# A change to a kernel

A Trainium2 kernel in raw Bass. Each change is traced through the code before it is run; then its result is given, and at the end why.

## The inputs

The reference program's inputs, by name, type and shape:

~~~text
x: float32 [64, 64, 1024]
itok_B_78_3631: int32 [64]
itok_B_0_7: int32 [64]
itok_B_2182_4065: int32 [64]
_lenS: int32 [64]
L0_cond_log_dt: float32 [64]
L0_cond_C: float32 [64, 64, 2]
L0_cond_log_A_real: float32 [64, 64]
L0_cond_A_imag: float32 [64, 64]
L0_cond_D: float32 [64]
L1_cond_W_sess: float32 [8, 64, 128]
L1_cond_b_sess: float32 [8, 128]
L1_cond_W2: float32 [128, 64]
L1_cond_b2: float32 [64]
~~~

## The kernel

This version passes the check below. Parts that the changes do not touch are left out, as marked.

~~~python
import math
from contextlib import ExitStack
import concourse.bass as bass
from concourse import mybir
# ... lines 5 to 10 stand in the diff
N = 64
HID, SESS = 128, 8
P = 128
CH = T // P
# ... lines 15 to 28 stand in the diff
    eng.wait_ge(sem, value)
def build_program(nc, x, len1, sid, len2, chans, log_dt, cc, log_a, a_imag, dskip, w_sess, b_sess, w2, b2, out):
    kr = nc.dram_tensor("kr", (C, KPAD), F32, kind="Internal").ap()
    x_rows = x.rearrange("b c t -> (b c) t")
    out_rows = out.rearrange("b c t -> (b c) t")
    toeplitz = bass.AP(kr.tensor, 0, [[KPAD, C], [1, P], [1, T]])
    ctx = ExitStack()
    early = ExitStack()
    late = ExitStack()
    with ctx:
        def sb(name, shape, dt=F32, where=ctx):
            return where.enter_context(nc.sbuf_tensor(name, shape, dt))
# ... lines 41 to 101 stand in the diff
        wbl = sb("wbl", [P, 2, 2, HID], F32R)
# ... lines 103 to 138 stand in the diff
        conv_done = sem("conv_done")
        y_done = sem("y_done")
        xn_loaded = [sem(f"xn_loaded{n}") for n in range(2)]
        ys_loaded = [sem(f"ys_loaded{n}") for n in range(2)]
        wg_loaded = [sem(f"wg_loaded{n}") for n in range(2)]
        wb_zero = sem("wb_zero")
        wbh_done = sem("wbh_done")
        wbl_done = sem("wbl_done")
        t2_done = sem("t2_done")
        xc_done = sem("xc_done")
        xch_done = sem("xch_done")
# ... lines 150 to 155 left out
        out_done = sem("out_done")
        stored = [sem(f"stored{n}") for n in range(2)]
        block = ctx.enter_context(nc.Block())
        STEPS = 2 * PAIRS
        def steps_of(eng, step):
            for k in (2, 3):
                step(-1, k)
            for k in range(4):
                step(0, k)
            with eng.Fori(1, STEPS // 4 - 1) as i:
                for k in range(4):
# ... lines 167 to 226 stand in the diff
                sp.dma_start(ys[:, m % 2, :, :].rearrange("p i n -> p (i n)"),
                             y[:, bass.ds(q, 1), :, :, :].rearrange("p q i b c -> p (q i b c)")
                             ).then_inc(ys_loaded[m % 2], 16)
                need(sp, xc_done, i * 4 + (2 * m - 2))
                sp.dma_start(xin[:, m % 2, :], x_rows[bass.ds(i * (2 * P) + m * P, P), :]
# ... lines 232 to 238 stand in the diff
                sp.wait_ge(out_done, i * 4 + (2 * m + 2))
                sp.dma_start(out_rows[bass.ds(i * (2 * P) + m * P, P), :], z[:, m % 2, :]
# ... lines 241 to 246 stand in the diff
                for m in range(2):
                    if not isinstance(i, int) or 2 * i + m + 2 < PAIRS:
                        load_pair(i, m + 2)
                    if not isinstance(i, int) or 2 * i + m > 0:
                        store_pair(i - (1 - m), 1 - m)
            moves2(0)
            with sp.Fori(1, PAIRS // 2 - 1) as i:
                moves2(i)
            moves2(PAIRS // 2 - 1)
            store_pair(PAIRS // 2 - 1, 1)
            for n in range(2):
                sp.wait_ge(stored[n], 16 * (PAIRS // 2))
        @block.gpsimd
        def _(pool):
            nc.gpsimd.memset(dplace[:], 0.0)
            nc.gpsimd.memset(zrow[:], 0.0).then_inc(d_zero, 1)
            nc.gpsimd.memset(ones[:], 1.0).then_inc(ident_done, 1)
            pool.wait_ge(ident_done, 1)
            nc.gpsimd.affine_select(out=ident[:], in_=ones[:], compare_op=ALU.is_equal, fill=0.0, base=0,
                                    pattern=[[-1, P]], channel_multiplier=1).then_inc(ident_done, 1)
            nc.gpsimd.iota(exps_i[:, 0, :], pattern=[[-1, RAD]], base=RAD - 1, channel_multiplier=0).then_inc(iota_done, 1)
            nc.gpsimd.iota(exps_i[:, 1, :], pattern=[[-RAD, RAD]], base=RAD * (RAD - 1),
                           channel_multiplier=0).then_inc(iota_done, 1)
            nc.gpsimd.iota(time_i[:], pattern=[[P, CH]], base=P - 1, channel_multiplier=-1).then_inc(iota_done, 1)
            nc.gpsimd.iota(row_i[:], pattern=[[1, T]], base=0, channel_multiplier=0).then_inc(iota_done, 1)
            for n in range(2):
                pool.wait_ge(iota_done, 4 + n)
                nc.gpsimd.iota(chan_i[n * C:(n + 1) * C, :], pattern=[[0, 1]], base=0,
# ... lines 275 to 280 stand in the diff
                pool.wait_ge(z_done, i * 4 + (k + 1))
                half = slice((k % 2) * HALF, (k % 2 + 1) * HALF)
                m = (k // 2) % 2
                nc.gpsimd.tensor_tensor(z[:, m, half], z[:, m, half], xc[:, m, half], ALU.add).then_inc(out_done, 1)
            for k in range(4):
                step(0, k)
            with pool.Fori(1, STEPS // 4 - 1) as i:
                for k in range(4):
                    step(i, k)
            for k in range(4):
# ... lines 291 to 333 stand in the diff
                need(act, mm1_done, i * 4 + (2 * m - 2))
                q = i * 2 + m
                for b in range(2):
                    part = slice(b * C, (b + 1) * C)
                    nc.scalar.activation(wbh[part, m % 2, b, :], wg[part, m % 2, :], ACT.Copy,
                                         scale=cmask[part, bass.ds(q, 1)]).then_inc(wbh_done, 1)
            act.wait_ge(wb_zero, 4)
            def step(i, k):
                if isinstance(i, int) and 4 * i + k == -2:
                    split_sess(0, 0)
                if exists(i, k) and k % 2 == 0 and exists(i, k + 2):
                    split_sess(i, k // 2 + 1)
                if exists(i, k + 2):
                    act.wait_ge(xc_done, i * 4 + (k + 3))
                    need(act, mm1_done, i * 4 + (k + 1))
                    m = ((k + 2) // 2) % 2
                    half = slice((k % 2) * HALF, (k % 2 + 1) * HALF)
                    nc.scalar.copy(xch[:, k % 2, :], xc[:, m, half]).then_inc(xch_done, 1)
                if exists(i, k + 1):
                    n = (k + 1) % 2
                    act.wait_ge(tables_done, 1)
                    act.wait_ge(mm1_done, i * 4 + (k + 2))
                    need(act, mm2_done, i * 4 + k)
                    for b in range(2):
                        col = i * 4 + (2 * ((k + 1) // 2) + b)
                        nc.scalar.activation(hid[:, n, b, :], ps_h[:, n, b, :], ACT.Gelu,
                                             bias=bias_t[:, bass.ds(col, 1)]).then_inc(hid_done, 1)
            steps_of(act, step)
        @block.vector
        def _(dve):
            steps = [0]
            def link(ins):
# ... lines 366 to 373 stand in the diff
                nc.vector.memset(phase[part, 1:2], v + 0.25)
# ... lines 375 to 384 stand in the diff
            link(TS(s[10], s[2], 0.5, 0.25, ALU.mult, ALU.add))
            TS(s[9], s[10], MAGIC, -MAGIC, ALU.add, ALU.add)
            link(TS(s[8], s[8], -MAGIC, None, ALU.add))
            STT(s[3], s[2], 0.5, s[8], ALU.mult, ALU.subtract)
            TT(s[4], s[10], s[9], ALU.subtract).then_inc(red_half, 1)
            TT(s[11], s[0], s[0], ALU.mult)
            link(TT(s[12], ai[:], ai[:], ALU.mult))
            link(TT(s[11], s[11], s[12], ALU.add))
            link(nc.vector.reciprocal(s[11], s[11]))
            dve.wait_ge(sin_half, 2)
            link(TS(s[12], s[5], -1.0, 1.0, ALU.mult, ALU.add))
            link(nc.vector.reciprocal(s[12], s[12]))
            STT(s[13], s[5], 2.0, s[12], ALU.mult, ALU.mult)
            STT(s[14], s[6], 2.0, s[6], ALU.mult, ALU.mult)
            link(STT(s[15], s[6], 2.0, s[7], ALU.mult, ALU.mult))
            TS(s[12], s[14], -1.0, 1.0, ALU.mult, ALU.add)
            link(STT(s[16], s[13], 1.0, s[15], ALU.add, ALU.mult))
            link(TT(s[12], s[13], s[12], ALU.mult))
            link(TT(s[12], s[12], s[14], ALU.subtract))
            TT(s[13], c_re, s[12], ALU.mult)
            TT(s[14], c_im, s[16], ALU.mult)
            TT(s[15], c_re, s[16], ALU.mult)
            link(TT(s[17], c_im, s[12], ALU.mult))
            TT(s[13], s[13], s[14], ALU.subtract)
            link(TT(s[15], s[15], s[17], ALU.add))
            TT(s[12], s[13], s[0], ALU.mult)
            TT(s[14], s[15], ai[:], ALU.mult)
            TT(s[16], s[13], ai[:], ALU.mult)
            link(TT(s[17], s[15], s[0], ALU.mult))
            TT(s[14], s[14], s[12], ALU.subtract)
            link(TT(s[16], s[16], s[17], ALU.add))
            for n in range(2):
                part = slice(n * N, (n + 1) * N)
                sign = 1.0 - 2.0 * n
                nc.vector.tensor_copy(stack[:, 0, part], s[2])
                nc.vector.tensor_copy(stack[:, 1, part], s[1])
                STT(stack[:, 2, part], s[14], 2.0 * sign, s[11], ALU.mult, ALU.mult)
                STT(stack[:, 3, part], s[16], -2.0 * sign, s[11], ALU.mult, ALU.mult).then_inc(stack_done, 1)
# ... lines 423 to 494 stand in the diff
                nc.vector.tensor_tensor(
# ... lines 496 to 518 stand in the diff
            def split_sess(i, m):
                dve.wait_ge(wbh_done, i * 4 + (2 * m + 2))
                q = i * 2 + m
                for b in range(2):
                    part = slice(b * C, (b + 1) * C)
                    last = nc.vector.scalar_tensor_tensor(
                        wbl[part, m % 2, b, :], wg[part, m % 2, :], cmask[part, bass.ds(q, 1)],
                        wbh[part, m % 2, b, :], ALU.mult, ALU.subtract)
                last.then_inc(wbl_done, 1)
            def step(i, k):
                hf = k % 2
                half = slice(hf * HALF, (hf + 1) * HALF)
                if exists(i, k + 2):
# ... lines 532 to 535 left out
                    need(dve, out_done, i * 4 + (k - 1))
                    nc.vector.tensor_tensor(
                        xc[:, m, half].rearrange("p (i t) -> p i t", t=P),
                        ps_t[:, hf, :].rearrange("p (i t) -> p i t", t=P)[:, :, ::-1],
                        xin[:, m, half].rearrange("p (i t) -> p i t", t=P), ALU.add).then_inc(xc_done, 1)
                if isinstance(i, int) and 4 * i + k == -2:
# ... lines 542 to 544 left out
                if exists(i, k):
                    need(dve, z_done, i * 4 + (k - 1))
                    q = i * 2 + k // 2
                    nc.vector.tensor_scalar(tmask[:, hf, :], row_t[:, half], len2_p[:, bass.ds(q, 1)], None,
                                            ALU.is_lt).then_inc(tmask_done, 1)
                if exists(i, k + 2):
                    m = ((k + 2) // 2) % 2
                    dve.wait_ge(xch_done, i * 4 + (k + 3))
                    nc.vector.tensor_tensor(xcl[:, hf, :], xc[:, m, half], xch[:, hf, :],
                                            ALU.subtract).then_inc(xcl_done, 1)
                if exists(i, k):
# ... lines 556 to 558 left out
                    if hf == 0:
                        need(dve, stored[m], i * 16 + 0)
                    nc.vector.scalar_tensor_tensor(z[:, m, half], ps_y[:, hf, :], b2_col[:], tmask[:, hf, :],
                                                   ALU.add, ALU.mult).then_inc(z_done, 1)
            dve.wait_ge(in_late, 64)
            steps_of(dve, step)
        @block.tensor
        def _(pe):
            def transpose_x(i, m):
                pe.wait_ge(x_loaded[m % 2], i * 32 + (32 * (m // 2) + 32))
                need(pe, xl_done, i * 2 + m)
                for j in range(CH):
# ... lines 571 to 618 stand in the diff
                if exists(i, k + 2):
                    hf, m = k % 2, ((k + 2) // 2) % 2
                    if hf == 0:
                        pe.wait_ge(ys_loaded[m], i * 16 + (16 * ((k + 2) // 4) + 16))
                    need(pe, xc_done, i * 4 + (k + 1))
                    for j in range(4):
                        last = nc.tensor.transpose(ps_t[:, hf, j * P:(j + 1) * P], ys[:, m, 4 * hf + j, :], ident[:])
                    last.then_inc(t2_done, 1)
                if exists(i, k + 1):
                    hf, m = (k + 1) % 2, ((k + 1) // 2) % 2
                    pe.wait_ge(xcl_done, i * 4 + (k + 2))
                    pe.wait_ge(wbl_done, i * 2 + ((k + 1) // 2 + 1))
                    need(pe, hid_done, i * 8 + 2 * k)
                    for b in range(2):
                        for t, (w, v) in enumerate(((wbh, xch), (wbh, xcl), (wbl, xch))):
                            last = nc.tensor.matmul(ps_h[:, hf, b, :], w[:, m, b, :], v[:, hf, :],
                                                    start=(t == 0), stop=(t == 2))
                    last.then_inc(mm1_done, 1)
                if exists(i, k):
                    hf = k % 2
                    pe.wait_ge(hid_done, i * 8 + (2 * k + 2))
                    need(pe, z_done, i * 4 + (k - 1))
                    for b in range(2):
                        last = nc.tensor.matmul(ps_y[b * C:(b + 1) * C, hf, :], w2_s[:], hid[:, hf, b, :],
                                                start=True, stop=True)
                    last.then_inc(mm2_done, 1)
            steps_of(pe, step)
_INS = ["x", "itok_B_78_3631", "itok_B_0_7", "itok_B_2182_4065", "_lenS", "L0_cond_log_dt", "L0_cond_C",
        "L0_cond_log_A_real", "L0_cond_A_imag", "L0_cond_D", "L1_cond_W_sess", "L1_cond_b_sess", "L1_cond_W2",
        "L1_cond_b2"]
def kernel(**inputs):
# ... lines 650 to 656 stand in the diff
        arrays[f"in_{name}"] = a
        args.append(nc.dram_tensor(f"in_{name}", a.shape, mybir.dt.from_np(a.dtype), kind="ExternalInput").ap())
    args.append(nc.dram_tensor("out_0", (B, C, T), F32, kind="ExternalOutput").ap())
    x, len1, sid, len2, chans, log_dt, cc, log_a, a_imag, dskip, w_sess, b_sess, w2, b2, out = args
    build_program(nc, x, len1, sid, len2, chans, log_dt, cc, log_a, a_imag, dskip, w_sess, b_sess, w2, b2, out)
    r = run_bass_kernel_spmd(nc, [arrays], core_ids=[0])
    return r.results[0]["out_0"]
~~~

## The check

Each version is built for the chip and then run in the instruction-level simulator with its race detector on. The run must end, and the outputs must be finite and agree with the reference within bounds. A version can fail by a data race, a semaphore race, a deadlock, NaN or inf, wrong values, a read of memory that it has not written, or a refusal by the build. The simulator fills memory that was never written with NaN and refuses most reads of bytes that still belong to an earlier tile. The race detector takes semaphore waits and drains, with what follows from them, as order. Queue order serves between TensorE's matmuls and transposes, except in the row-tile case below; on another engine it does not order a compute instruction's write after an earlier compute instruction's read, whatever the distance. It also counts as data races, when nothing orders them, two engines on one PSUM bank and 32-partition quadrant, reads included; two matmuls from different row tiles of one tiling mode into one bank and quadrant; and two Pool instructions in which different Q7 cores both read or both write the same 16 partitions, the cores being counted from each operand's start partition. A wait on an engine's compute instruction covers its earlier compute instructions. Most reads of SBUF or PSUM bytes last written under another tensor's name are refused, padding included.

## Change 1, to the kernel above

~~~diff
--- before.py
+++ after.py
@@ -5,6 +5,7 @@
 F32 = mybir.dt.float32
 F32R = mybir.dt.float32r
 I32 = mybir.dt.int32
+F16 = mybir.dt.float16
 ALU = mybir.AluOpType
 ACT = mybir.ActivationFunctionType
 B, C, T = 64, 64, 1024
@@ -15,14 +16,18 @@
 PAIRS = C // 2
 HALF = T // 2
 RAD = 32
-LAG0 = 3
+FAR = 5
+NEAR0 = T - P * FAR
+WSLOTS = 4
 KPAD = T + P
 QUAD = 4
-GROUPS = 4
-GC = C // GROUPS
+BODIES = C // QUAD
+AHEAD = 2
 MAGIC = 1.5 * 2.0 ** 23
 TURN = 6.283185
 INV_TURN = 1.0 / (2.0 * math.pi)
+LN2_HI = 0.693359375
+LN2_LO = math.log(2.0) - LN2_HI
 def need(eng, sem, value):
     if isinstance(value, int) and value <= 0:
         return
@@ -41,61 +46,64 @@
         def sem(name):
             return ctx.enter_context(nc.semaphore(name))
         ident = sb("ident", [P, P])
-        ones = sb("ones", [P, P])
-        time_i = sb("time_i", [P, CH], I32)
-        time_rev = sb("time_rev", [P, CH])
         mask1 = sb("mask1", [P, CH, B])
-        row_i = sb("row_i", [P, T], I32)
-        row_t = sb("row_t", [P, T])
-        chan_i = sb("chan_i", [P, 1], I32)
-        chan_of = sb("chan_of", [P, 1])
-        ints = sb("ints", [P, 4, B], I32)
-        ints_f = sb("ints_f", [P, 4, B])
+        row_t = sb("row_t", [P, T], F16)
+        sids = sb("sids", [1, B], I32)
         len2_p = sb("len2_p", [P, PAIRS])
         cmask = sb("cmask", [P, PAIRS])
-        sess_i = sb("sess_i", [SESS, 1], I32)
-        sess_of = sb("sess_of", [SESS, 1])
-        onehot = sb("onehot", [SESS, B])
-        bs = sb("bs", [SESS, HID])
         bias_t = sb("bias_t", [P, B])
         w2_s = sb("w2_s", [HID, C])
         b2_col = sb("b2_col", [P, 1])
         xin = sb("xin", [P, 2, T])
+        ones = sb("ones", [P, P], where=early)
+        row_i = sb("row_i", [P, T], I32, where=early)
+        time_i = sb("time_i", [P, CH], I32, where=early)
+        time_rev = sb("time_rev", [P, CH], where=early)
+        chan_i = sb("chan_i", [P, 1], I32, where=early)
+        chan_of = sb("chan_of", [P, 1], where=early)
+        ints = sb("ints", [P, 4, B], I32, where=early)
+        ints_f = sb("ints_f", [P, 4, B], where=early)
+        sess_i = sb("sess_i", [SESS, 1], I32, where=early)
+        sess_of = sb("sess_of", [SESS, 1], where=early)
+        onehot = sb("onehot", [SESS, B], where=early)
+        bs = sb("bs", [SESS, HID], where=early)
         la = sb("la", [C, N], where=early)
         ai = sb("ai", [C, N], where=early)
         ccs = sb("ccs", [C, N, 2], where=early)
         ld = sb("ld", [C, 1], where=early)
+        power = sb("power", [C, 1], I32, where=early)
+        tiny = sb("tiny", [C, 4], where=early)
         dt_c = sb("dt_c", [C, 1], where=early)
-        small = sb("small", [C, 20, N], where=early)
+        small = sb("small", [C, 18, N], where=early)
         stack = sb("stack", [C, 4, P], where=early)
-        par = sb("par", [P, 4, C], where=early)
         exps_i = sb("exps_i", [P, 2, RAD], I32, where=early)
-        exps = sb("exps", [P, 2, RAD], where=early)
-        phase = sb("phase", [P, 4], where=early)
-        mag1 = sb("mag1", [P, C, RAD], where=early)
-        mag2 = sb("mag2", [P, C, RAD], where=early)
-        turns = sb("turns", [P, 2, GC, RAD], where=early)
-        nearest = sb("nearest", [P, 3, GC, RAD], where=early)
-        wave = sb("wave", [P, 3, GC, RAD], where=early)
-        e1 = sb("e1", [P, 2, GC, RAD], where=early)
-        e2 = sb("e2", [P, 2, GC, RAD], where=early)
-        dplace = sb("dplace", [P, C // QUAD, RAD], where=early)
-        krow = sb("krow", [P, GROUPS, GC // QUAD, RAD], where=early)
         zrow = sb("zrow", [C, P], where=early)
         early.close()
         y = sb("y", [P, PAIRS, CH, 2, C])
-        wf = sb("wf", [P, 2, T], where=late)
-        wh = sb("wh", [P, 2, T], F32R, where=late)
-        wl = sb("wl", [P, 2, T], F32R, where=late)
-        xh = sb("xh", [P, 2, 2, LAG0 + CH, B], F32R, where=late)
-        xl = sb("xl", [P, 2, 2, LAG0 + CH, B], F32R, where=late)
+        par = sb("par", [P, 4, C], where=late)
+        exps = sb("exps", [P, 2, RAD], where=late)
+        phase = sb("phase", [P, 4], where=late)
+        mag = sb("mag", [P, 2, C, RAD], where=late)
+        turns = sb("turns", [P, 2, QUAD, RAD], where=late)
+        nearest = sb("nearest", [P, 3, QUAD, RAD], where=late)
+        wave = sb("wave", [P, 3, QUAD, RAD], where=late)
+        e1 = sb("e1", [P, QUAD, RAD], where=late)
+        e2 = sb("e2", [P, QUAD, RAD], where=late)
+        dplace = sb("dplace", [P, BODIES, RAD], where=late)
+        krow = sb("krow", [P, RAD], where=late)
+        wf = sb("wf", [P, WSLOTS, T], where=late)
+        wh = sb("wh", [P, 2, T - NEAR0], F32R, where=late)
+        wl = sb("wl", [P, 2, T - NEAR0], F32R, where=late)
+        xh = sb("xh", [P, 2, 2, CH, B], F32R, where=late)
+        xl = sb("xl", [P, 2, 2, CH, B], F32R, where=late)
+        xf = sb("xf", [P, 2, 2, 1 + CH - FAR, B], where=late)
         late.close()
         ys = sb("ys", [P, 2, CH, P])
         xc = sb("xc", [P, 2, T])
         xch = sb("xch", [P, 2, HALF], F32R)
         xcl = sb("xcl", [P, 2, HALF], F32R)
         hid = sb("hid", [P, 2, 2, HALF])
-        tmask = sb("tmask", [P, 2, HALF])
+        tmask = sb("tmask", [P, 2, HALF], F16)
         z = sb("z", [P, 2, T])
         wg = sb("wg", [P, 2, HID])
         wbh = sb("wbh", [P, 2, 2, HID], F32R)
@@ -103,36 +111,44 @@
         ps_t = ctx.enter_context(nc.psum_tensor("ps_t", [P, 2, 512], F32))
         ps_y = ctx.enter_context(nc.psum_tensor("ps_y", [P, 2, 512], F32))
         ps_h = ctx.enter_context(nc.psum_tensor("ps_h", [P, 2, 2, 512], F32))
-        in_small = sem("in_small")
+        in_ld = sem("in_ld")
+        in_la = sem("in_la")
+        in_ai = sem("in_ai")
         in_ints = sem("in_ints")
+        in_sids = sem("in_sids")
         in_late = sem("in_late")
         in_d = sem("in_d")
         ident_done = sem("ident_done")
         iota_done = sem("iota_done")
         d_zero = sem("d_zero")
         chain = sem("chain")
-        dt_done = sem("dt_done")
+        abs_done = sem("abs_done")
         red_half = sem("red_half")
         sin_half = sem("sin_half")
         stack_done = sem("stack_done")
         par_t = sem("par_t")
+        par_done = sem("par_done")
         mag_arg = sem("mag_arg")
+        mag_rest = sem("mag_rest")
         mag_done = sem("mag_done")
+        maker = sem("maker")
         wave_arg = sem("wave_arg")
         wave_done = sem("wave_done")
+        sum_done = sem("sum_done")
         e_done = sem("e_done")
         k_done = sem("k_done")
         krow_done = sem("krow_done")
         k_pad = sem("k_pad")
-        k_stored = [sem(f"k_stored{g}") for g in range(GROUPS)]
+        k_stored = sem("k_stored")
         onehot_done = sem("onehot_done")
         bias_mm = sem("bias_mm")
         tables_done = sem("tables_done")
         x_zero = sem("x_zero")
         x_loaded = [sem(f"x_loaded{n}") for n in range(2)]
-        w_loaded = [sem(f"w_loaded{n}") for n in range(2)]
+        w_loaded = [sem(f"w_loaded{n}") for n in range(WSLOTS)]
         xt_done = sem("xt_done")
         xh_done = sem("xh_done")
+        xf_done = sem("xf_done")
         xl_done = sem("xl_done")
         wh_done = sem("wh_done")
         wl_done = sem("wl_done")
@@ -167,60 +183,69 @@
                     step(i, k)
             for k in range(4):
                 step(STEPS // 4 - 1, k)
+        def rounds_of(eng, body):
+            body(0)
+            with eng.Fori(1, BODIES - AHEAD) as i:
+                body(i)
+            for i in range(BODIES - AHEAD, BODIES):
+                body(i)
+        def makes(i):
+            return not isinstance(i, int) or i < BODIES - AHEAD
         def exists(i, k):
             return not isinstance(i, int) or 0 <= 4 * i + k < STEPS
         @block.sync
         def _(sp):
-            sp.dma_start(ld[:], log_dt.rearrange("(h a) -> h a", a=1)).then_inc(in_small, 16)
-            sp.dma_start(la[:], log_a).then_inc(in_small, 16)
-            sp.dma_start(ai[:], a_imag).then_inc(in_small, 16)
-            sp.dma_start(ccs[:], cc).then_inc(in_small, 16)
-            for n, v in enumerate((len1, len2, chans, sid)):
-                sp.dma_start(ints[:, n, :], bass.AP(v.tensor, 0, [[0, P], [1, B]])).then_inc(in_ints, 16)
+            sp.dma_start(ld[:], log_dt.rearrange("(h a) -> h a", a=1)).then_inc(in_ld, 16)
+            sp.dma_start(la[:], log_a).then_inc(in_la, 16)
             def load_x(i, m):
                 need(sp, xt_done, i * 2 + (m - 1))
                 for h in range(2):
                     src = x[:, bass.ds(i * 4 + (2 * m + h), 1), :].rearrange("b c t -> (b c) t")
                     sp.dma_start(xin[h * B:(h + 1) * B, m % 2, :], src).then_inc(x_loaded[m % 2], 16)
             def load_w(i, k):
-                need(sp, wl_done, i * 4 + (k - 1))
+                need(sp, conv_done, i * 4 + (k - WSLOTS + 1))
                 src = toeplitz[bass.ds(i * 4 + k, 1)].rearrange("h s c -> (h s) c")
-                sp.dma_start(wf[:, k % 2, :], src).then_inc(w_loaded[k % 2], 16)
+                sp.dma_start(wf[:, k % WSLOTS, :], src).then_inc(w_loaded[k % WSLOTS], 16)
+            def store_kernels(j):
+                sp.wait_ge(krow_done, j + 1)
+                dst = kr[bass.ds(j * QUAD, QUAD), 0:T].rearrange("h (a b) -> h a b", b=RAD)
+                for q in range(QUAD):
+                    sp.dma_start(dst[q], krow[RAD * q:RAD * (q + 1), :]).then_inc(k_stored, 16)
             load_x(0, 0)
+            for n, v in enumerate((len1, len2, chans, sid)):
+                sp.dma_start(ints[:, n, :], bass.AP(v.tensor, 0, [[0, P], [1, B]])).then_inc(in_ints, 16)
+            sp.dma_start(sids[:], sid.rearrange("(a b) -> a b", a=1)).then_inc(in_sids, 16)
             load_x(0, 1)
             sp.wait_ge(d_zero, 1)
             for q in range(QUAD):
                 sp.dma_start(dplace[RAD * q + RAD - 1:RAD * q + RAD, :, RAD - 1:RAD],
-                             bass.AP(dskip.tensor, q, [[C, 1], [QUAD, C // QUAD], [1, 1]]),
+                             bass.AP(dskip.tensor, q, [[C, 1], [QUAD, BODIES], [1, 1]]),
                              allow_slow_non_contiguous=True).then_inc(in_d, 16)
             sp.dma_start(kr[:, T:KPAD], zrow[:]).then_inc(k_pad, 16)
             sp.dma_start(bs[:], b_sess).then_inc(in_late, 16)
             sp.dma_start(w2_s[:], w2).then_inc(in_late, 16)
             for n in range(2):
                 sp.dma_start(b2_col[n * C:(n + 1) * C, :], b2.rearrange("(s a) -> s a", a=1)).then_inc(in_late, 16)
-            for g in range(GROUPS):
-                sp.wait_ge(krow_done, g + 1)
-                for q in range(QUAD):
-                    dst = bass.AP(kr.tensor, (GC * g + q) * KPAD, [[RAD, RAD], [QUAD * KPAD, GC // QUAD], [1, RAD]])
-                    sp.dma_start(dst, krow[RAD * q:RAD * (q + 1), g, :, :]).then_inc(k_stored[g], 16)
+            load_x(0, 2)
             sp.wait_ge(k_pad, 16)
-            sp.wait_ge(k_stored[0], 16 * QUAD)
-            load_w(0, 0)
-            load_w(0, 1)
-            for g in range(1, GROUPS):
-                sp.wait_ge(k_stored[g], 16 * QUAD)
-            def loads1(i):
-                for m in range(2):
-                    if not isinstance(i, int) or 4 * i + 2 * m + 2 < C:
-                        load_w(i, 2 * m + 2)
-                    if not isinstance(i, int) or 4 * i + 2 * m + 4 < C:
-                        load_x(i, m + 2)
-                    if not isinstance(i, int) or 4 * i + 2 * m + 3 < C:
-                        load_w(i, 2 * m + 3)
-            loads1(0)
-            with sp.Fori(1, C // 4 - 1) as i:
-                loads1(i)
-            loads1(C // 4 - 1)
+            store_kernels(0)
+            sp.wait_ge(k_stored, 16 * QUAD)
+            for k in range(WSLOTS):
+                load_w(0, k)
+            store_kernels(1)
+            def body1(i):
+                if makes(i) or i < BODIES - 1:
+                    sp.wait_ge(k_stored, i * (16 * QUAD) + 2 * 16 * QUAD)
+                    load_x(i, 3)
+                    load_w(i, 4)
+                    load_w(i, 5)
+                if makes(i):
+                    load_x(i, 4)
+                    store_kernels(i + AHEAD)
+                if makes(i) or i < BODIES - 1:
+                    load_w(i, 6)
+                    load_w(i, 7)
+            rounds_of(sp, body1)
             def load_pair(i, m):
                 need(sp, t2_done, i * 4 + (2 * m - 2))
                 q = i * 2 + m
@@ -232,7 +257,7 @@
                              ).then_inc(xn_loaded[m % 2], 16)
                 need(sp, wbl_done, i * 2 + (m - 1))
                 for b in range(2):
-                    s = sp.value_load(ints[0:1, 3, bass.ds(i * 4 + (2 * m + b), 1)], min_val=0, max_val=SESS - 1)
+                    s = sp.value_load(sids[0:1, bass.ds(i * 4 + (2 * m + b), 1)], min_val=0, max_val=SESS - 1)
                     sp.dma_start(wg[b * C:(b + 1) * C, m % 2, :],
                                  w_sess[bass.ds(s, 1)].rearrange("s c n -> (s c) n")).then_inc(wg_loaded[m % 2], 16)
             def store_pair(i, m):
@@ -241,6 +266,7 @@
                              ).then_inc(stored[m % 2], 16)
             sp.wait_ge(xt_done, PAIRS)
             sp.wait_ge(y_done, C)
+            sp.wait_ge(in_sids, 16)
             load_pair(0, 0)
             load_pair(0, 1)
             def moves2(i):
@@ -275,6 +301,12 @@
                                channel_multiplier=1).then_inc(iota_done, 1)
             pool.wait_ge(iota_done, 6)
             nc.gpsimd.iota(sess_i[:], pattern=[[0, 1]], base=0, channel_multiplier=1).then_inc(iota_done, 1)
+            pool.wait_ge(par_done, 1)
+            rest = slice(AHEAD * QUAD, C)
+            count = C - AHEAD * QUAD
+            nc.gpsimd.tensor_tensor(
+                mag[:, :, rest, :], par[:, 1, rest].unsqueeze(1).unsqueeze(3).to_broadcast([P, 2, count, RAD]),
+                exps[:].unsqueeze(2).to_broadcast([P, 2, count, RAD]), ALU.mult).then_inc(mag_rest, 1)
             def step(i, k):
                 if not exists(i, k):
                     return
@@ -291,43 +323,49 @@
                 step(STEPS // 4 - 1, k)
         @block.scalar
         def _(act):
-            act.wait_ge(in_small, 64)
-            nc.scalar.activation(dt_c[:], ld[:], ACT.Exp).then_inc(dt_done, 1)
-            nc.scalar.activation(small[:, 0, :], la[:], ACT.Exp).then_inc(dt_done, 1)
+            act.dma_start(ai[:], a_imag).then_inc(in_ai, 16)
+            act.dma_start(ccs[:], cc).then_inc(in_ai, 16)
+            act.wait_ge(in_la, 16)
+            nc.scalar.activation(small[:, 0, :], la[:], ACT.Exp).then_inc(abs_done, 1)
             act.wait_ge(red_half, 1)
             nc.scalar.activation(small[:, 5, :], small[:, 1, :], ACT.Tanh, scale=0.5).then_inc(sin_half, 1)
             nc.scalar.activation(small[:, 6:8, :], small[:, 3:5, :], ACT.Sin, scale=TURN).then_inc(sin_half, 1)
+            first = slice(0, AHEAD * QUAD)
             act.wait_ge(mag_arg, 1)
-            nc.scalar.activation(mag1[:], mag1[:], ACT.Exp).then_inc(mag_done, 1)
-            act.wait_ge(mag_arg, 2)
-            nc.scalar.activation(mag2[:], mag2[:], ACT.Exp).then_inc(mag_done, 1)
-            for g in range(GROUPS):
-                for n in range(3):
-                    act.wait_ge(wave_arg, 3 * g + n + 1)
-                    nc.scalar.activation(wave[:, n], wave[:, n], ACT.Sin, scale=-TURN,
-                                         bias=phase[:, 3:4] if n == 2 else phase[:, 2:3]).then_inc(wave_done, 1)
+            nc.scalar.activation(mag[:, :, first, :], mag[:, :, first, :], ACT.Exp).then_inc(mag_done, 1)
+            def waves(j):
+                act.wait_ge(wave_arg, j * 2 + 1)
+                nc.scalar.activation(wave[:, 0:2], wave[:, 0:2], ACT.Sin, scale=-TURN, bias=phase[:, 2:3]
+                                     ).then_inc(wave_done, 1)
+                act.wait_ge(wave_arg, j * 2 + 2)
+                nc.scalar.activation(wave[:, 2], wave[:, 2], ACT.Sin, scale=-TURN, bias=phase[:, 3:4]
+                                     ).then_inc(wave_done, 1)
+            waves(0)
+            waves(1)
+            rest = slice(AHEAD * QUAD, C)
+            act.wait_ge(mag_rest, 1)
+            nc.scalar.activation(mag[:, :, rest, :], mag[:, :, rest, :], ACT.Exp).then_inc(mag_done, 1)
             def split_x(i, m):
                 act.wait_ge(xt_done, i * 2 + (m + 1))
                 need(act, conv_done, i * 4 + (2 * m - 2))
-                nc.scalar.copy(xh[:, m % 2, :, LAG0:, :],
-                               ps_t[:].rearrange("p n f -> p (n f)").rearrange("p (j h b) -> p h j b", h=2, b=B)
-                               ).then_inc(xh_done, 1)
+                xt = ps_t[:].rearrange("p n f -> p (n f)").rearrange("p (j h b) -> p h j b", h=2, b=B)
+                nc.scalar.copy(xh[:, m % 2], xt).then_inc(xh_done, 1)
+                nc.scalar.copy(xf[:, m % 2, :, 1:, :], xt[:, :, 0:CH - FAR, :]).then_inc(xf_done, 1)
             def split_w(i, k):
-                act.wait_ge(w_loaded[k % 2], i * 32 + (16 * (k // 2) + 16))
+                act.wait_ge(w_loaded[k % WSLOTS], i * 16 + (16 * (k // WSLOTS) + 16))
                 need(act, conv_done, i * 4 + (k - 1))
-                nc.scalar.copy(wh[:, k % 2, :], wf[:, k % 2, :]).then_inc(wh_done, 1)
+                nc.scalar.copy(wh[:, k % 2, :], wf[:, k % WSLOTS, NEAR0:]).then_inc(wh_done, 1)
             split_x(0, 0)
             split_w(0, 0)
             def body1(i):
                 for m in range(2):
                     split_w(i, 2 * m + 1)
-                    if not isinstance(i, int) or 2 * i + m + 1 < PAIRS:
+                    if makes(i) or 2 * i + m + 1 < PAIRS:
                         split_x(i, m + 1)
+                        if m == 0 and makes(i):
+                            waves(i + AHEAD)
                         split_w(i, 2 * m + 2)
-            body1(0)
-            with act.Fori(1, C // 4 - 1) as i:
-                body1(i)
-            body1(C // 4 - 1)
+            rounds_of(act, body1)
             def split_sess(i, m):
                 act.wait_ge(tables_done, 1)
                 act.wait_ge(wg_loaded[m % 2], i * 32 + (32 * (m // 2) + 32))
@@ -366,8 +404,7 @@
                 steps[0] += 1
                 ins.then_inc(chain, 1)
                 dve.wait_ge(chain, steps[0])
-            nc.vector.memset(xh[:, :, :, 0:LAG0, :].bitcast(F32), 0.0).then_inc(x_zero, 1)
-            nc.vector.memset(xl[:, :, :, 0:LAG0, :].bitcast(F32), 0.0).then_inc(x_zero, 1)
+            nc.vector.memset(xf[:, :, :, 0, :], 0.0).then_inc(x_zero, 1)
             for n, v in enumerate((0.25, 0.0)):
                 part = slice(n * N, (n + 1) * N)
                 nc.vector.memset(phase[part, 0:1], v)
@@ -375,10 +412,22 @@
                 nc.vector.memset(phase[part, 2:3], v * TURN)
                 last = nc.vector.memset(phase[part, 3:4], (v + 0.25) * TURN)
             link(last)
-            s = [small[:, n, :] for n in range(20)]
+            s = [small[:, n, :] for n in range(18)]
             c_re, c_im = ccs[:, :, 0], ccs[:, :, 1]
-            dve.wait_ge(dt_done, 2)
             TT, TS, STT = nc.vector.tensor_tensor, nc.vector.tensor_scalar, nc.vector.scalar_tensor_tensor
+            whole, rem, poly = tiny[:, 0:1], tiny[:, 1:2], tiny[:, 2:3]
+            dve.wait_ge(in_ld, 16)
+            link(TS(whole, ld[:], 1.0 / math.log(2.0), MAGIC, ALU.mult, ALU.add))
+            link(TS(whole, whole, -MAGIC, -126.0, ALU.add, ALU.max))
+            link(STT(rem, whole, -LN2_HI, ld[:], ALU.mult, ALU.add))
+            link(STT(rem, whole, -LN2_LO, rem, ALU.mult, ALU.add))
+            TS(power[:], whole, 127.0, 2.0 ** 23, ALU.add, ALU.mult)
+            link(TS(poly, rem, 1.0 / math.factorial(7), None, ALU.mult))
+            for n in range(6, 0, -1):
+                link(STT(poly, poly, 1.0 / math.factorial(n), rem, ALU.add, ALU.mult))
+            link(STT(dt_c[:], poly, 1.0, power[:].bitcast(F32), ALU.add, ALU.mult))
+            dve.wait_ge(in_ai, 32)
+            dve.wait_ge(abs_done, 1)
             TS(s[1], s[0], dt_c[:], -1.0, ALU.mult, ALU.mult)
             link(TS(s[2], ai[:], dt_c[:], INV_TURN, ALU.mult, ALU.mult))
             TS(s[8], s[2], 0.5, MAGIC, ALU.mult, ALU.add)
@@ -423,72 +472,75 @@
             dve.wait_ge(iota_done, 7)
             link(nc.vector.tensor_copy(exps[:], exps_i[:]))
             dve.wait_ge(par_t, 1)
-            link(nc.vector.tensor_copy(par[:], ps_h[:, 1, 0, 0:4 * C].rearrange("p (q h) -> p q h", q=4)))
-            def spread(q, hs):
-                return par[:, q, hs].unsqueeze(2).to_broadcast([P, hs.stop - hs.start, RAD])
-            def expo(n, count):
-                return exps[:, n, :].unsqueeze(1).to_broadcast([P, count, RAD])
-            every = slice(0, C)
-            TT(mag1[:], spread(1, every), expo(0, C), ALU.mult).then_inc(mag_arg, 1)
-            TT(mag2[:], spread(1, every), expo(1, C), ALU.mult).then_inc(mag_arg, 1)
-            for g in range(GROUPS):
-                hs = slice(GC * g, GC * (g + 1))
-                TT(turns[:, 0], spread(0, hs), expo(0, GC), ALU.mult)
-                link(TT(turns[:, 1], spread(0, hs), expo(1, GC), ALU.mult))
-                for n, (t, ph) in enumerate(((0, 0), (1, 0), (1, 1))):
-                    last = TS(nearest[:, n], turns[:, t], phase[:, ph:ph + 1], MAGIC, ALU.add, ALU.add)
-                link(last)
-                for n, t in enumerate((0, 1, 1)):
-                    STT(wave[:, n], nearest[:, n], MAGIC, turns[:, t], ALU.subtract, ALU.subtract
-                        ).then_inc(wave_arg, 1)
-                if g == 0:
-                    dve.wait_ge(mag_done, 2)
-                if g >= 2:
-                    dve.wait_ge(k_done, g - 1)
-                dve.wait_ge(wave_done, 3 * g + 1)
-                TT(e1[:, g % 2], wave[:, 0], mag1[:, hs], ALU.mult)
-                dve.wait_ge(wave_done, 3 * g + 3)
-                TT(wave[:, 1], wave[:, 1], spread(2, hs), ALU.mult)
-                link(TT(wave[:, 2], wave[:, 2], spread(3, hs), ALU.mult))
-                link(TT(wave[:, 1], wave[:, 1], wave[:, 2], ALU.add))
-                TT(e2[:, g % 2], wave[:, 1], mag2[:, hs], ALU.mult).then_inc(e_done, 1)
-                if g == 0:
-                    dve.wait_ge(in_ints, 64)
-                    nc.vector.tensor_copy(time_rev[:], time_i[:])
-                    nc.vector.tensor_copy(row_t[:], row_i[:])
-                    nc.vector.tensor_copy(chan_of[:], chan_i[:])
-                    nc.vector.tensor_copy(sess_of[:], sess_i[:])
-                    link(nc.vector.tensor_copy(ints_f[:], ints[:]))
-                    TT(mask1[:], time_rev[:].unsqueeze(2).to_broadcast([P, CH, B]),
-                       ints_f[:, 0, :].unsqueeze(1).to_broadcast([P, CH, B]), ALU.is_lt)
-                    TS(onehot[:], ints_f[0:SESS, 3, :], sess_of[:], None, ALU.is_equal).then_inc(onehot_done, 1)
-                    for n in range(2):
-                        part = slice(n * C, (n + 1) * C)
-                        own = ints_f[part].rearrange("p v (q b) -> p v q b", b=2)
-                        nc.vector.tensor_copy(len2_p[part, :], own[:, 1, :, n])
-                        last = TS(cmask[part, :], own[:, 2, :, n], chan_of[part, :], None, ALU.is_gt)
-                    link(last)
-                    dve.wait_ge(in_d, 64)
-                if g >= 1:
-                    finish_kernel = g - 1
-                    dve.wait_ge(k_done, g)
-                    TT(krow[:, finish_kernel], ps_h[:, 0, (g - 1) % 2, 0:P].rearrange("p (h b) -> p h b", b=RAD),
-                       dplace[:, GC // QUAD * (g - 1):GC // QUAD * g, :], ALU.add).then_inc(krow_done, 1)
-            g = GROUPS
-            dve.wait_ge(k_done, g)
-            TT(krow[:, g - 1], ps_h[:, 0, (g - 1) % 2, 0:P].rearrange("p (h b) -> p h b", b=RAD),
-               dplace[:, GC // QUAD * (g - 1):GC // QUAD * g, :], ALU.add).then_inc(krow_done, 1)
+            nc.vector.tensor_copy(par[:], ps_h[:, 1, 0, 0:4 * C].rearrange("p (q h) -> p q h", q=4)
+                                  ).then_inc(par_done, 1)
+            dve.wait_ge(par_done, 1)
+            first = AHEAD * QUAD
+            TT(mag[:, :, 0:first, :], par[:, 1, 0:first].unsqueeze(1).unsqueeze(3).to_broadcast([P, 2, first, RAD]),
+               exps[:].unsqueeze(2).to_broadcast([P, 2, first, RAD]), ALU.mult).then_inc(mag_arg, 1)
+            MAKER = 5
+            def angles(j):
+                own = par[:, 0, bass.ds(j * QUAD, QUAD)]
+                need(dve, e_done, j * 1)
+                TT(turns[:], own.unsqueeze(1).unsqueeze(3).to_broadcast([P, 2, QUAD, RAD]),
+                   exps[:].unsqueeze(2).to_broadcast([P, 2, QUAD, RAD]), ALU.mult).then_inc(maker, 1)
+                dve.wait_ge(maker, j * MAKER + 1)
+                TS(nearest[:, 0:2], turns[:], phase[:, 0:1], MAGIC, ALU.add, ALU.add).then_inc(maker, 1)
+                TS(nearest[:, 2], turns[:, 1], phase[:, 1:2], MAGIC, ALU.add, ALU.add).then_inc(maker, 1)
+                dve.wait_ge(maker, j * MAKER + 2)
+                STT(wave[:, 0:2], nearest[:, 0:2], MAGIC, turns[:], ALU.subtract, ALU.subtract).then_inc(wave_arg, 1)
+                dve.wait_ge(maker, j * MAKER + 3)
+                STT(wave[:, 2], nearest[:, 2], MAGIC, turns[:, 1], ALU.subtract, ALU.subtract).then_inc(wave_arg, 1)
+            def factors(j):
+                hs = bass.ds(j * QUAD, QUAD)
+                dve.wait_ge(wave_done, j * 2 + 2)
+                need(dve, k_done, j * 1)
+                for n in (1, 2):
+                    TT(wave[:, n], wave[:, n], par[:, n + 1, hs].unsqueeze(2).to_broadcast([P, QUAD, RAD]), ALU.mult
+                       ).then_inc(maker, 1)
+                TT(e1[:], wave[:, 0], mag[:, 0, hs, :], ALU.mult)
+                dve.wait_ge(maker, j * MAKER + 5)
+                TT(wave[:, 1], wave[:, 1], wave[:, 2], ALU.add).then_inc(sum_done, 1)
+                dve.wait_ge(sum_done, j + 1)
+                TT(e2[:], wave[:, 1], mag[:, 1, hs, :], ALU.mult).then_inc(e_done, 1)
+            def finish_kernels(j):
+                dve.wait_ge(k_done, j + 1)
+                need(dve, k_stored, j * (16 * QUAD))
+                TT(krow[:], ps_h[:, 0, 0, 0:RAD], dplace[:, bass.ds(j, 1), :].rearrange("p j b -> p (j b)"), ALU.add
+                   ).then_inc(krow_done, 1)
+            angles(0)
+            dve.wait_ge(mag_done, 1)
+            factors(0)
+            dve.wait_ge(in_d, 64)
+            angles(1)
+            finish_kernels(0)
+            factors(1)
+            finish_kernels(1)
+            dve.wait_ge(in_ints, 64)
+            nc.vector.tensor_copy(time_rev[:], time_i[:])
+            nc.vector.tensor_copy(row_t[:], row_i[:])
+            nc.vector.tensor_copy(chan_of[:], chan_i[:])
+            nc.vector.tensor_copy(sess_of[:], sess_i[:])
+            link(nc.vector.tensor_copy(ints_f[:], ints[:]))
+            TT(mask1[:], time_rev[:].unsqueeze(2).to_broadcast([P, CH, B]),
+               ints_f[:, 0, :].unsqueeze(1).to_broadcast([P, CH, B]), ALU.is_lt)
+            TS(onehot[:], ints_f[0:SESS, 3, :], sess_of[:], None, ALU.is_equal).then_inc(onehot_done, 1)
+            for n in range(2):
+                part = slice(n * C, (n + 1) * C)
+                own = ints_f[part].rearrange("p v (q b) -> p v q b", b=2)
+                nc.vector.tensor_copy(len2_p[part, :], own[:, 1, :, n])
+                last = TS(cmask[part, :], own[:, 2, :, n], chan_of[part, :], None, ALU.is_gt)
+            link(last)
             dve.wait_ge(bias_mm, 1)
             nc.vector.tensor_copy(bias_t[:], ps_h[:, 1, 1, 0:B]).then_inc(tables_done, 1)
             def split_x(i, m):
                 dve.wait_ge(xh_done, i * 2 + (m + 1))
                 nc.vector.tensor_tensor(
-                    xl[:, m % 2, :, LAG0:, :],
-                    ps_t[:].rearrange("p n f -> p (n f)").rearrange("p (j h b) -> p h j b", h=2, b=B),
-                    xh[:, m % 2, :, LAG0:, :], ALU.subtract).then_inc(xl_done, 1)
+                    xl[:, m % 2], ps_t[:].rearrange("p n f -> p (n f)").rearrange("p (j h b) -> p h j b", h=2, b=B),
+                    xh[:, m % 2], ALU.subtract).then_inc(xl_done, 1)
             def split_w(i, k):
                 dve.wait_ge(wh_done, i * 4 + (k + 1))
-                nc.vector.tensor_tensor(wl[:, k % 2, :], wf[:, k % 2, :], wh[:, k % 2, :],
+                nc.vector.tensor_tensor(wl[:, k % 2, :], wf[:, k % WSLOTS, NEAR0:], wh[:, k % 2, :],
                                         ALU.subtract).then_inc(wl_done, 1)
             def keep_y(i, k):
                 dve.wait_ge(conv_done, i * 4 + (k + 1))
@@ -496,23 +548,29 @@
                     y[:, :, :, :, bass.ds(i * 4 + k, 1)].rearrange("p q i b c -> p i q (b c)"),
                     ps_y[:, k % 2, :].rearrange("p (i q b) -> p i q b", i=CH, b=2),
                     mask1[:].rearrange("p i (q b) -> p i q b", b=2), ALU.mult).then_inc(y_done, 1)
-            for g in range(GROUPS):
-                dve.wait_ge(k_stored[g], 16 * QUAD)
-            dve.wait_ge(k_pad, 16)
             split_x(0, 0)
             split_w(0, 0)
+            dve.wait_ge(k_pad, 16)
             def body1(i):
                 for m in range(2):
+                    if not (isinstance(i, int) and i == 0 and m == 0):
+                        keep_y(i, 2 * m - 1)
                     split_w(i, 2 * m + 1)
+                    if m == 0 and makes(i):
+                        if isinstance(i, int) and i == 0:
+                            dve.wait_ge(mag_done, 2)
+                        angles(i + AHEAD)
+                    if makes(i) or 2 * i + m + 1 < PAIRS:
+                        split_x(i, m + 1)
+                    if m == 1 and makes(i):
+                        finish_kernels(i + AHEAD)
                     keep_y(i, 2 * m)
-                    if not isinstance(i, int) or 2 * i + m + 1 < PAIRS:
-                        split_x(i, m + 1)
+                    if m == 0 and makes(i):
+                        factors(i + AHEAD)
+                    if makes(i) or 2 * i + m + 1 < PAIRS:
                         split_w(i, 2 * m + 2)
-                    keep_y(i, 2 * m + 1)
-            body1(0)
-            with dve.Fori(1, C // 4 - 1) as i:
-                body1(i)
-            body1(C // 4 - 1)
+            rounds_of(dve, body1)
+            keep_y(BODIES - 1, 3)
             for t in (wbh, wbl):
                 for b in range(2):
                     nc.vector.memset(t[(1 - b) * C:(2 - b) * C, :, b, :].bitcast(F32), 0.0).then_inc(wb_zero, 1)
@@ -571,48 +629,50 @@
                     last = nc.tensor.transpose(ps_t[:, j // 4, (j % 4) * P:(j % 4 + 1) * P],
                                                xin[:, m % 2, j * P:(j + 1) * P], ident[:])
                 last.then_inc(xt_done, 1)
+            def kernels(j):
+                pe.wait_ge(e_done, j + 1)
+                need(pe, krow_done, j * 1)
+                for q in range(QUAD):
+                    last = nc.tensor.matmul(ps_h[RAD * q:RAD * (q + 1), 0, 0, 0:RAD], e2[:, q, :], e1[:, q, :],
+                                            start=True, stop=True)
+                last.then_inc(k_done, 1)
             pe.wait_ge(ident_done, 2)
             transpose_x(0, 0)
             pe.wait_ge(stack_done, 2)
             for q in range(4):
                 last = nc.tensor.transpose(ps_h[:, 1, 0, q * C:(q + 1) * C], stack[:, q, :], ident[0:C, 0:C])
             last.then_inc(par_t, 1)
-            for g in range(GROUPS):
-                pe.wait_ge(e_done, g + 1)
-                if g >= 2:
-                    pe.wait_ge(krow_done, g - 1)
-                for h in range(GC):
-                    q, col = h % QUAD, h // QUAD
-                    last = nc.tensor.matmul(ps_h[RAD * q:RAD * (q + 1), 0, g % 2, col * RAD:(col + 1) * RAD],
-                                            e2[:, g % 2, h, :], e1[:, g % 2, h, :], start=True, stop=True)
-                last.then_inc(k_done, 1)
+            kernels(0)
+            kernels(1)
             pe.wait_ge(onehot_done, 1)
             pe.wait_ge(in_late, 64)
             nc.tensor.matmul(ps_h[:, 1, 1, 0:B], bs[:], onehot[:], start=True, stop=True).then_inc(bias_mm, 1)
             def conv(i, k):
                 n, h, xs = k % 2, k % 2, (k // 2) % 2
                 pe.wait_ge(wl_done, i * 4 + (k + 1))
+                pe.wait_ge(xf_done, i * 2 + (k // 2 + 1))
                 pe.wait_ge(xl_done, i * 2 + (k // 2 + 1))
                 need(pe, y_done, i * 4 + (k - 1))
-                for d in range(CH):
-                    first = min(d, CH - 4)
-                    src = slice(LAG0 + first - d, LAG0 + CH - d)
-                    cols = slice(T - P * (d + 1), T - P * d)
+                for d in range(FAR):
+                    cols = slice(T - NEAR0 - P * (d + 1), T - NEAR0 - P * d)
                     for t, (w, v) in enumerate(((wh, xh), (wh, xl), (wl, xh))):
-                        last = nc.tensor.matmul(ps_y[:, n, first * B:], w[:, n, cols], v[:, xs, h, src, :],
-                                                start=(d == 0 and t == 0), stop=(d == CH - 1 and t == 2))
+                        nc.tensor.matmul(ps_y[:, n, d * B:], w[:, n, cols], v[:, xs, h, 0:CH - d, :],
+                                         start=(d == 0 and t == 0), stop=False)
+                for d in range(FAR, CH):
+                    first = min(d, CH - 2)
+                    last = nc.tensor.matmul(ps_y[:, n, first * B:], wf[:, k % WSLOTS, T - P * (d + 1):T - P * d],
+                                            xf[:, xs, h, 1 + first - d:1 + CH - d, :], start=False, stop=(d == CH - 1))
                 last.then_inc(conv_done, 1)
-            pe.wait_ge(x_zero, 2)
+            pe.wait_ge(x_zero, 1)
             def body1(i):
                 for m in range(2):
+                    if makes(i) or 2 * i + m + 1 < PAIRS:
+                        transpose_x(i, m + 1)
                     conv(i, 2 * m)
-                    if not isinstance(i, int) or 2 * i + m + 1 < PAIRS:
-                        transpose_x(i, m + 1)
                     conv(i, 2 * m + 1)
-            body1(0)
-            with pe.Fori(1, C // 4 - 1) as i:
-                body1(i)
-            body1(C // 4 - 1)
+                    if m == 0 and makes(i):
+                        kernels(i + AHEAD)
+            rounds_of(pe, body1)
             pe.wait_ge(xl_done, PAIRS)
             pe.wait_ge(y_done, C)
             def step(i, k):
@@ -650,7 +710,7 @@
     import numpy as np
     import concourse.bacc as bacc
     from concourse.bass_utils import run_bass_kernel_spmd
-    nc = bacc.Bacc("TRN2", target_bir_lowering=False, num_devices=1)
+    nc = bacc.Bacc("TRN2", target_bir_lowering=False, num_devices=1, dynamic_dma_scratch_size=8192)
     arrays, args = {}, []
     for name in _INS:
         a = np.ascontiguousarray(inputs[name])
~~~

### Trace

1. The diff, hunk by hunk.
   - Constants: `FAR = 5`, `NEAR0 = 384`, `WSLOTS = 4`, `BODIES = 16`, `AHEAD = 2`, and `F16`.
   - Buffers: setup tensors move to `early` (under `y`) and generator tensors to `late`. `wf` gets 4 slots, `wh`/`wl` shrink to 640 columns, and `xf` is new. `row_t` and `tmask` become F16, and `sids` is new.
   - Semaphores: `in_ld`, `in_la`, `in_ai`, `in_sids`, `abs_done`, `par_done`, `mag_rest`, `maker`, `sum_done` and `xf_done` are added, and `k_stored` becomes a single one.
   - SP: kernels are stored one quad per body, `load_w` is 4 deep, and the session id is read from `sids`.
   - Pool: one added `tensor_tensor` on the rest of `mag`.
   - ACT: `waves`, a split of x into `xh` and `xf`, and a narrower `split_w`.
   - DVE: polynomial exp, `angles`/`factors`/`finish_kernels`, and a reordered body.
   - PE: `kernels(j)` into `ps_h[..., 0, 0, 0:32]`, and `conv` with near (F32R) and far (F32) parts.
   - Builder: `dynamic_dma_scratch_size=8192`.

2. Space. The `ctx` tensors before `y` are 512+2048+2048+256+128+128+256+256+32+8192 = 13856 bytes, and `y` is 131072. The `late` tensors are 1024+256+32+16384+1024+1536+1536+512+512+2048+128+16384+5120+5120+8192+8192+4096 = 72096. The total is 217024. The Trainium skill's SBUF page gives 224 KiB active less the descriptor scratch. With 8192 of scratch, about 221,000 remain and about 4,000 bytes are free. The later set (`ys` to `wbl`) is 48128, so it fits.

3. Aliasing of `y` over `early`. Could `keep_y(0,0)` overwrite bytes still being read? `zrow` is covered by `dve.wait_ge(k_pad, 16)`, `bs`/`onehot` by `bias_mm`, `stack` by `par_t`, and the int tables by `link(last)`. `ones` is read by Pool before the iotas that `iota_done, 7` covers. This closes.

4. Aliasing of `ys`...`wbl` over `late`. `ys` loads follow `sp.wait_ge(y_done, C)`, which comes after every `factors` and `angles`. `krow` is read by DMA, and SP waits `k_stored` up to 14*64+128 = 1024 = 16*64. `tmask` lands on `wf`, whose reads precede `conv_done` 64, waited by `keep_y(BODIES - 1, 3)`. No overlap is left open.

5. Polynomial exp. With `poly = rem/7!`, the loop n = 6..1 applies `(poly + 1/n!)*rem`, and the last line forms `(poly + 1)*2^whole`. `power` is (whole+127)*2^23, an exact float turned into int32. `power` has no wait of its own, but the `link` after it covers it. The values are right.

6. Generator counts. `angles` adds 3 to `maker` and `factors` adds 2, so MAKER = 5 matches. For j = 0 the waits are 1, 2, 3, 5; for j = 7 they are 36, 37, 38, 40; for j = 15 they are 76, 77, 78, 80. `wave` is rewritten after `need(dve, e_done, j * 1)`, and `e1`/`e2` after `k_done`. The Pool write to `mag` reads `par` and `exps` after `par_done`, and the DVE's first quads are disjoint from it. ACT waits `mag_rest`, and DVE waits `mag_done, 2` before `factors(2)`.

7. Kernel store. `finish_kernels(j)` needs `k_stored` j*64, and SP waits 64 before `store_kernels(1)`, then 128 in body 0 before `store_kernels(2)`. Every threshold is the full sum of what has been issued, so an early engine completion cannot meet it. Bank use: PE writes `ps_h` bank (0,0) after `krow_done` j, and DVE reads it after `k_done` j+1.

8. Deadlock check. In body 0, PE runs transpose 1, conv 0, conv 1, kernels(2), transpose 2, conv 2, conv 3. DVE runs split_w 1, angles(2), split_x 1, keep_y 0, factors(2), split_w 2, keep_y 1, split_w 3, split_x 2, finish(2), keep_y 2, split_w 4. kernels(2) needs `e_done` 3, from factors(2), which needs conv 0. finish(2) comes after kernels(2). The last trips, i = 14 and 15, load x 31 and w up to 63 only. No cycle appears.

9. `conv` indices. Near d = 0 uses `wh` 512:640 and d = 4 uses 0:128, with output widths 512-64d against 8-d blocks. Far d = 5 uses `xf` 1:4 (192 columns at 320), d = 6 uses 1:3 (128 at 384), and d = 7 uses 0:2 (the zero block, then x block 0, at 384). All are inside 4 blocks. `start` falls only on the first full-width matmul. The far part reads `wf` directly, whose load is behind `wl_done` through `wh_done`, and its slot is reloaded only after `conv_done` k-3. The values are right.

10. The x split and `ps_t`. ACT issues `nc.scalar.copy(xh[:, m % 2], xt).then_inc(xh_done, 1)` and then `nc.scalar.copy(xf[:, m % 2, :, 1:, :], xt[:, :, 0:CH - FAR, :]).then_inc(xf_done, 1)`. `xt` is `ps_t` viewed with j strides of 128 columns, so `0:3` is columns 0..383 of the first `ps_t` bank, on all partitions. Is DVE kept off that bank meanwhile? DVE `split_x` has only `dve.wait_ge(xh_done, i * 2 + (m + 1))`, then reads all of `ps_t`. For (0,0) the wait is `xh_done` 1, met when the first copy ends, exactly when the second copy may run. No DVE line waits `xf_done`; the only waiter is PE in `conv`. Nor does ACT wait `xl_done` before the `xf` copy. So the ACT read and the DVE read of one bank, all four quadrants, have no order either way. The Trainium skill's PSUM page counts reads against reads as a collision, ScalarE with VectorE included, and the check does too.

11. The same gap for writes. `transpose_x(0, 1)` waits, beside `x_loaded`, only `need(pe, xl_done, 1)` and then overwrites `ps_t`. PE issues it before `conv(0, 0)`, so `xf_done` 1 has not been waited. `xl_done` follows `xh_done`, not the `xf` copy, so a write after the ACT read is unordered as well. It repeats for the later even pairs.

12. Other operands. F16 `row_t` holds 0..1023 exactly, `tmask` holds 0 or 1, and `z` is still F32. `sids` is waited with `in_sids` before `value_load`. Nothing is refused here.

13. Weighing. Space, values, counts and the pipeline order hold. The unordered pair in step 10 exists on every schedule from the first `split_x(0, 0)`, and step 11 adds a second on the same bytes. The forecast is a data race on the first `ps_t` bank between the ACT copy into `xf` and the DVE subtraction into `xl`.

Verdict before the run: it fails with a data race (chance of passing: 4 in 100).

### Result

The version failed with a data race.

~~~text
PsumBankConflict: PSUM bank conflict (core 0): DVE READ(ps_t) and the earlier Activation READ(ps_t) both use PSUM bank 0, partitions 0-31, and nothing orders them: the earlier instruction is Activation instruction #13 and engine DVE is only synchronized with Activation instructions through #12.
Prior Instruction I-614 : ACT TensorCopy out=[dt.float32@xf_set+64:[[1024, 128], [256, 2], [1, 192]]] in=[dt.float32@ps_t_set:[[1024, 128], [64, 2], [128, 3], [1, 64]]]  update:S[xf_done]++1
Current Instruction I-1092 : DVE TensorTensor wait:S[xh_done]>=1 out=[dt.float32r@xl_set:[[2048, 128], [1, 1024]]] in=[dt.float32@ps_t_set:[[1024, 128], [64, 2], [128, 8], [1, 64]], dt.float32r@xh_set:[[2048, 128], [1, 1024]]] op=AluOpType.subtract  update:S[xl_done]++1
~~~

## Trying a fix

Steps 10 and 11 found it: instruction #13, the `xf` copy, reads `ps_t` bank 0 while the DVE `split_x` waits only `xh_done` 1, covered by #12. The wait must be on `xf_done`, whose count is the same, which also puts `xl_done` and `transpose_x` behind that copy.

~~~diff
--- before.py
+++ after.py
@@ -535,5 +535,5 @@
             nc.vector.tensor_copy(bias_t[:], ps_h[:, 1, 1, 0:B]).then_inc(tables_done, 1)
             def split_x(i, m):
-                dve.wait_ge(xh_done, i * 2 + (m + 1))
+                dve.wait_ge(xf_done, i * 2 + (m + 1))
                 nc.vector.tensor_tensor(
                     xl[:, m % 2], ps_t[:].rearrange("p n f -> p (n f)").rearrange("p (j h b) -> p h j b", h=2, b=B),
~~~

Each ACT `split_x` raises `xf_done` once, after the `xh` copy, so the new wait covers both copies. The DVE read then follows both ACT reads, and the next transpose follows through `xl_done`. Between the two copies ACT waits for nothing, so no cycle is added, and no space or count changes. The remaining risk is a second fault hidden behind this early stop, in the generator pipeline or in values; the printed counts show none. Chance of passing: 87 in 100.

The patched version passed the check.

The pass confirms that `xf_done` orders both ACT reads of `ps_t` before the DVE read in the simulator; the patched version was not run on a chip. The patch cures the fault. It gives up only the overlap of the `xf` copy with the DVE subtraction, which was the collision itself. `xh_done` now has no waiter. Issuing the `xf` copy before the `xh` copy would be another place to mend.

## Why change 1 failed

The deciding rule stands in the check and in the Trainium skill's PSUM page: two engines on one bank and quadrant collide, reads included. A wait on an engine's compute instruction covers that instruction and the earlier compute instructions, not the next one. In the earlier kernel ACT read `ps_t` once per pair in `split_x`, and that read itself carried `xh_done`.

A chip would likely be harmed (not run): `xh_done` releases DVE just as ACT may start the second read. The page measures ScalarE and VectorE reads of one bank and quadrant raising `PSUM_COLLISION`, with mostly wrong data.

The trace in hindsight. The forecast was right, and by the real cause. Step 10 decided it: it names the two reads, the missing wait on `xf_done`, the first pair and the bank, as the message does. The byte total of 217024 with about 4,000 free, the `maker` waits, the `k_stored` sums and the far `conv` slices all recount as written. Step 11's second fault, the transpose over `ps_t` without an order after the `xf` read, is real by the code, though the message does not report it. The patched version lacks it, since `xl_done` there follows both copies. The patched version also bears out the closings on space, aliasing, counts and deadlock, as far as the simulator goes.

To carry over. When a change adds a second read of a PSUM bank behind an instruction whose semaphore releases another engine onto the same bank and quadrant, check that the increment which the other engine waits for sits on the last of the reads or is ordered after it, even where all parties only read.
